# A change to a kernel

A Trainium2 kernel in Tile for eight cores. Each change is traced through the code before it is run; then its result is given, and at the end why.

## The inputs

From the reference program:

~~~python
kernel_name = 'mk_conv_preact_d2_conv_nchw512_53fb84'
~~~

The reference program's inputs, by name, type and shape, before any split over the cores:

~~~text
x: bfloat16 [8, 512, 64, 64]
L0_conv_w_q: bfloat16 [512, 512]
L0_conv_w_off1: bfloat16 [64]
L0_conv_b_off1: bfloat16 [64]
L0_conv_w_off2: bfloat16 [2, 64]
L0_conv_w_kv: bfloat16 [1024, 512]
L0_conv_w_out: bfloat16 [512, 512]
L0_conv_b_out: bfloat16 [512]
L1_conv_conv_w: bfloat16 [32, 512]
L1_conv_conv_b: bfloat16 [32]
L1_conv_dw_w: bfloat16 [32, 1, 3, 3]
L1_conv_dw_b: bfloat16 [32]
L1_conv_fc1_w: bfloat16 [256, 1024]
L1_conv_fc1_b: bfloat16 [256]
L1_conv_fc2_w: bfloat16 [1024, 256]
L1_conv_fc2_b: bfloat16 [1024]
L1_conv_de_w: bfloat16 [32, 1, 3, 3]
L1_conv_de_b: bfloat16 [32]
L1_conv_out_w: bfloat16 [512, 32]
L1_conv_out_b: bfloat16 [512]
~~~

## The kernel

This version passes the check below. Parts that the changes do not touch are left out, as marked.

~~~python
import contextlib
import numpy as np
from concourse import mybir, bass
from concourse.libnrt import (
    PhysicalAddress,
    get_dma_mask_from_physical,
    logical_to_physical_core_id,
)
BF = mybir.dt.bfloat16
F32 = mybir.dt.float32
U32 = mybir.dt.uint32
ACT = mybir.ActivationFunctionType
OP = mybir.AluOpType
AX = mybir.AxisListType
POOL = mybir.EngineType.Pool
NC_ = 8
GROUPS = [list(range(8))]
def input_shard_spec():
    return {}
class Plan:
    caps = {"xc": 5, "S": 2, "P": 4, "Z": 1, "rz": 3, "O": 2, "att": 2, "W": 1, "fo": 4}
    hop = 0.2
    comm = 4.8
    def __init__(self, nb, step):
        self.ops, self.frees = {}, {}
        for b in range(nb):
            self.sample(b, nb)
        for kind in ("Sp", "Zp", "Zl", "Op", "On", "T3p"):
            seq = [n for n in self.ops if n[0] == kind]
            for a, c in zip(seq, seq[1:]):
                self.ops[c][2].append(a)
        self.succ = {n: [] for n in self.ops}
        for n, o in self.ops.items():
            for d in o[2]:
                self.succ[d].append(n)
        level = {}
        for n in reversed(self.topo()):
            o = self.ops[n]
            level[n] = o[1] + o[4] + self.hop + max([level[c] for c in self.succ[n]], default=0.0)
        self.prio = {n: n[1] * step - level[n] for n in self.ops}
    def topo(self):
        nd = {n: len(o[2]) for n, o in self.ops.items()}
        out = [n for n, k in nd.items() if k == 0]
        for n in out:
            for c in self.succ[n]:
                nd[c] -= 1
                if nd[c] == 0:
                    out.append(c)
        return out
    def add(self, n, engine, length, deps, take=None, post=0.0, until=()):
        self.ops[n] = [engine, length, list(deps), take, post]
        if take:
            self.frees[take, n] = list(until)
    def sample(self, b, nb):
        def o(kind, *a):
            return (kind, b) + a
        add, R4 = self.add, range(4)
        add(o("X"), "SP", 0.6, [], "xc", 3.0, [o("T3e", t) for t in R4])
        for m in R4:
            for jt in range(2):
                add(o("Sp", m, jt), "PE", 0.29, [], "S", 0.0, [o("Se", m, jt)])
                take = ("P", 0.0, [o("Op", m), o("Zp", m)]) if jt == 0 else ()
                add(o("Se", m, jt), "ACT", 0.904, [o("Sp", m, jt)], *take)
            both = [o("Se", m, 0), o("Se", m, 1)]
            add(o("Zp", m), "PE", 0.55, both, "Z", 0.0, [o("Zl", m)])
            add(o("Zl", m), "ACT", 1.16, [o("Zp", m)], "rz", 0.0, [o("On", m)])
            add(o("Op", m), "PE", 0.55, both, "O", 0.0, [o("On", m)])
            take = ("att", 0.0, [o("Wp", t) for t in R4]) if m == 0 else ()
            add(o("On", m), "DVE", 0.61, [o("Op", m), o("Zl", m)], *take)
        for t in R4:
            add(o("Wp", t), "PE", 1.07, [o("On", m) for m in R4], "O", 0.0, [o("We", t)])
            add(o("We", t), "DVE", 0.67, [o("Wp", t), o("X")])
            add(o("sq", t), "DVE" if t % 2 else "ACT", 0.62, [o("We", t)])
        deps = [o(k, t) for k in ("We", "sq") for t in R4] + ([("T3s", b - 2, 0)] if b > 1 else [])
        add(o("Ws"), "Pool", 0.2, deps, None, self.comm)
        add(o("H1a"), "DVE", 0.14, [o("Ws")])
        add(o("H1p"), "PE", 0.1, [o("H1a")], "W", 0.0, [o("H2y")])
        add(o("H1e"), "DVE", 0.48, [o("H1p")])
        add(o("H1n"), "ACT", 0.34, [o("H1e")])
        add(o("H1c"), "DVE", 0.28, [o("H1n")])
        add(o("H2p"), "PE", 0.1, [o("H1c")])
        add(o("H2y"), "DVE", 0.07, [o("H2p")])
        add(o("H2q"), "PE", 0.53, [o("H1c")], "W", 0.0, [o("H2e")])
        add(o("H2e"), "DVE", 0.66, [o("H2q"), o("H2y")])
        add(o("H3p"), "PE", 0.66, [o("H2e")], "W", 0.0, [o("H3e")])
        add(o("H3e"), "DVE", 0.36, [o("H3p")])
        add(o("H4p"), "PE", 0.14, [o("H3e")], "W", 0.0, [o("H4e")])
        add(o("H4e"), "DVE", 0.17, [o("H4p")])
        add(o("H5p"), "PE", 0.5, [o("H4e")], "W", 0.0, [o("H5e")])
        add(o("H5e"), "DVE", 0.14, [o("H5p")])
        add(o("H5s"), "Pool", 0.2, [o("H5e")] + ([("T3s", 6, 0)] if b == nb - 1 else []), None, self.comm)
        add(o("T2a"), "DVE", 1.13, [o("H5s")])
        add(o("T2p"), "PE", 0.2, [o("T2a")], "W", 0.0, [o("T2e")])
        add(o("T2e"), "DVE", 0.81, [o("T2p")])
        for t in R4:
            gate = [("H1a", b + 1)] if b + 1 < nb else []
            add(o("T3p", t), "PE", 0.45, [o("T2e")] + gate, "O", 0.0, [o("T3e", t)])
            add(o("T3e", t), "DVE", 0.67, [o("T3p", t)], "fo", 0.0, [o("T3s", t)])
            add(o("T3s", t), "Pool", 0.25, [o("T3e", t)], None, 2.4)
    def order(self):
        owner, left = {}, {}
        for key, until in self.frees.items():
            left[key] = len(until)
            for n in until:
                owner.setdefault(n, []).append(key)
        nd = {n: len(o[2]) for n, o in self.ops.items()}
        ready = [n for n, k in nd.items() if k == 0]
        earliest = dict.fromkeys(self.ops, 0.0)
        engine = dict.fromkeys(("PE", "ACT", "DVE", "Pool", "SP"), 0.0)
        rings = {r: [] for r in self.caps}
        freed, last, out = {}, {}, []
        while len(out) < len(self.ops):
            best = None
            for n in ready:
                eng, _, _, take, _ = self.ops[n]
                t = max(engine[eng], earliest[n])
                if take and len(rings[take]) >= self.caps[take]:
                    t0 = freed.get((take, rings[take][-self.caps[take]]))
                    if t0 is None:
                        continue
                    t = max(t, t0)
                if best is None or (t, self.prio[n]) < best[:2]:
                    best = (t, self.prio[n], n)
            t, _, n = best
            eng, length, _, take, post = self.ops[n]
            ready.remove(n)
            out.append(n)
            if take:
                rings[take].append(n)
            engine[eng] = end = t + length
            for key in owner.get(n, ()):
                last[key] = max(last.get(key, 0.0), end + post + self.hop)
                left[key] -= 1
                if left[key] == 0:
                    freed[key] = last[key]
            for c in self.succ[n]:
                lat = post + (self.hop if self.ops[c][0] != eng else 0.0 if c[0] == n[0] else 0.13)
                earliest[c] = max(earliest[c], end + lat)
                nd[c] -= 1
                if nd[c] == 0:
                    ready.append(c)
        self.end = max(engine.values())
        return out
def kernel(tc, ins, outs):
# ... lines 145 to 150 left out
    tabs = [nc.dram_tensor(f"tab{m}", [8192, 64], BF) for m in range(4)]
# ... lines 152 to 157 left out
    for jt in range(2):
        for p in range(128):
            j = jt * 128 + p
            basep[p, jt, 0] = (j // 16) * 64.0 / 15.0 - 0.5
            basep[p, jt, 1] = (j % 16) * 64.0 / 15.0 - 0.5
    base_full = np.broadcast_to(basep[:, :, None, None, :], (128, 2, 4, 2, 2)).reshape(128, 32).copy()
    base_d = nc.inline_tensor(base_full)
    goff = np.zeros((128, 2, 4, 2), np.float32)
# ... lines 166 to 174 left out
    ):
        pa = stack.enter_context(tc.sbuf_pool(name="pa", bufs=1))
        wrk = pa
        nc.scalar.preload_act_table_set("natural_log_exp_and_others")
        def psS():
            return ps.tile([128, 1024], F32, name="S", tag="S")
        def psO():
            return ps.tile([128, 512], F32, name="O", tag="O")
        def psZ():
            return ps.tile([128, 512], F32, name="Z", tag="Z", bufs=1)
        def psW():
            return ps.tile([128, 512], F32, name="W", tag="W", bufs=1)
        ident_f = pa.tile([128, 128], F32, name="ident_f")
        nc.scalar.dma_start(out=ident_f[:], in_=ident_d[:])
        blk_f = cst.tile([128, 128], F32, name="blk_f")
        nc.scalar.dma_start(out=blk_f[:], in_=blk_d[:])
        xf = cst.tile([128, 4, 4096], BF, name="xf")
        xs = x[bass.ds(pid, 1)].rearrange("b (k p) h w -> p (b k) (h w)", p=128)
        wq_n = pa.tile([128, 4, 512], BF, name="wq_n")
        for k in range(4):
            for h in range(2):
                nc.sync.dma_start(out=xf[:, k, h * 2048 : h * 2048 + 2048], in_=xs[:, k, h * 2048 : h * 2048 + 2048])
        nc.sync.dma_start(out=wq_n[:], in_=ins["L0_conv_w_q"].rearrange("(t p) c -> p t c", p=128))
        woff1 = pa.tile([128, 1], F32, name="woff1")
        boff1 = pa.tile([128, 1], F32, name="boff1")
        w2b = pa.tile([128, 4], F32, name="w2b")
# ... lines 201 to 210 left out
        base_t = pa.tile([128, 32], F32, name="base_t")
        nc.sync.dma_start(out=base_t[:], in_=base_d[:])
        goff_t = pa.tile([128, 16], F32, name="goff_t")
        nc.sync.dma_start(out=goff_t[:], in_=goff_d[:])
        wkv_n = pa.tile([128, 8, 512], BF, name="wkv_n")
        nc.sync.dma_start(out=wkv_n[:], in_=ins["L0_conv_w_kv"].rearrange("(t p) c -> p t c", p=128))
        wo_n = pa.tile([128, 4, 512], BF, name="wo_n")
        nc.sync.dma_start(out=wo_n[:], in_=ins["L0_conv_w_out"].rearrange("(t p) c -> p t c", p=128))
        convw_n = pa.tile([32, 512], BF, name="convw_n")
        nc.sync.dma_start(out=convw_n[:], in_=ins["L1_conv_conv_w"])
        outw_n = pa.tile([128, 4, 32], BF, name="outw_n")
# ... lines 222 to 224 left out
        f1_n = pa.tile([128, 2, 160], BF, name="f1_n")
# ... lines 226 to 228 left out
        f2a_n = pa.tile([128, 256], BF, name="f2a_n")
        f2b_n = pa.tile([32, 256], BF, name="f2b_n")
        nc.sync.dma_start(out=f2a_n[:], in_=ins["L1_conv_fc2_w"][bass.ds(n0, 128), :])
        nc.sync.dma_start(out=f2b_n[:], in_=ins["L1_conv_fc2_w"][bass.ds(n1, 32), :])
        mask = cst.tile([128, 1], F32, name="mask")
        nc.sync.dma_start(out=mask[:], in_=msk_d[bass.ds(pid, 1), :].rearrange("o p -> p o"))
        f2brow = cst.tile([128, 160], BF, name="f2brow")
# ... lines 236 to 238 left out
        dwb = cst.tile([32, 1], F32, name="dwb")
        nc.gpsimd.dma_start(out=dwb[:], in_=ins["L1_conv_dw_b"].unsqueeze(1))
        dww = pa.tile([128, 9], BF, name="dww")
# ... lines 242 to 245 left out
        dew = pa.tile([128, 9], BF, name="dew")
        outb = cst.tile([128, 4], F32, name="outb")
        bout = cst.tile([128, 4], F32, name="bout")
        f1b = cst.tile([128, 2], F32, name="f1b")
        convb = cst.tile([32, 1], F32, name="convb")
        deb = cst.tile([32, 1], BF, name="deb")
# ... lines 252 to 260 left out
        ident = cst.tile([128, 128], BF, name="ident")
        nc.vector.tensor_copy(ident[:], ident_f[:])
        blk2_f = cst.tile([128, 128], F32, name="blk2_f")
        nc.vector.tensor_scalar(blk2_f[:], blk_f[:], 1.0 / 4096.0, None, op0=OP.mult)
        ones = cst.tile([128, 64], BF, name="ones")
        nc.gpsimd.memset(ones[:], 1.0)
        wkvT = pa.tile([128, 4, 1024], BF, name="wkvT")
        woT = cst.tile([128, 4, 512], BF, name="woT")
        flip = [0]
        def evac(dst, src):
            flip[0] ^= 1
            if flip[0]:
                nc.vector.tensor_copy(dst, src)
            else:
                nc.scalar.copy(dst, src)
        def transpose_weight(dst, src, t0):
            pt = ps.tile([128, 2048], BF, name="TS", tag="S")
            for k in range(4):
                for t in range(4):
                    nc.tensor.transpose(
                        pt[:, k * 512 + t * 128 : k * 512 + t * 128 + 128],
                        src[:, t0 + t, k * 128 : k * 128 + 128],
                        ident[:],
                    )
# ... lines 285 to 290 left out
        for i in range(10):
            c0 = 512 * (i % 4) + (2048 if i >= 6 else 0)
            nc.tensor.matmul(warm[:], lhsT=ident[:], rhs=xf[:, 3, c0 : c0 + 512], start=True, stop=True)
        wqp = ps.tile([128, 2048], BF, name="TS", tag="S")
        for k in range(4):
# ... lines 296 to 299 left out
        NB = 5
        st_b = pa.tile([128, 4, NB, 6], F32, name="st_b")
        mv = cst.tile([128, 4, 2], F32, name="mv")
        sa = cst.tile([128, 4], F32, name="sa")
        sq = cst.tile([128, 4], F32, name="sq")
        ND = NB * 512
        for k in range(4):
            for s in range(NB):
                nc.vector.bn_stats(st_b[:, k, s, :], xf[:, k, s * 512 : s * 512 + 512])
            junk = pa.tile([128, 4096 - ND], BF, name="junk", bufs=1)
            nc.scalar.activation(junk[:], xf[:, k, ND:], ACT.Copy, accum_out=sa[:, k : k + 1])
            junk2 = pa.tile([128, 4096 - ND], BF, name="junk2", tag="junk", bufs=1)
            nc.scalar.activation(junk2[:], xf[:, k, ND:], ACT.Square, accum_out=sq[:, k : k + 1])
            nc.vector.bn_aggr(mv[:, k, :], st_b[:, k].rearrange("p s d -> p (s d)"))
        me = cst.tile([128, 2, 4], F32, name="me")
        tmp4 = cst.tile([128, 4], F32, name="tmp4")
        f = ND / 4096.0
        nc.vector.tensor_tensor(tmp4[:], mv[:, :, 0], mv[:, :, 0], op=OP.mult)
        nc.vector.tensor_tensor(tmp4[:], tmp4[:], mv[:, :, 1], op=OP.add)
        nc.vector.tensor_scalar(sa[:], sa[:], 1.0 / 4096.0, None, op0=OP.mult)
        nc.vector.tensor_scalar(sq[:], sq[:], 1.0 / 4096.0, None, op0=OP.mult)
        nc.vector.scalar_tensor_tensor(me[:, 0, :], mv[:, :, 0], f, sa[:], op0=OP.mult, op1=OP.add)
        nc.vector.scalar_tensor_tensor(me[:, 1, :], tmp4[:], f, sq[:], op0=OP.mult, op1=OP.add)
        def group_norm(me_ap, ab, eps, wrk):
            pg = psW()
            nc.tensor.matmul(pg[:, 0:8], lhsT=blk_f[:], rhs=me_ap, start=True, stop=True)
            gs = wrk.tile([128, 2, 4], F32, name="gs")
            nc.vector.tensor_copy(gs[:].rearrange("p a b -> p (a b)"), pg[:, 0:8])
            t1 = wrk.tile([128, 4], F32, name="t1")
            nc.vector.tensor_tensor(t1[:], gs[:, 0, :], gs[:, 0, :], op=OP.mult)
            nc.vector.scalar_tensor_tensor(t1[:], gs[:, 1, :], eps, t1[:], op0=OP.add, op1=OP.subtract)
            nc.scalar.activation(t1[:], t1[:], ACT.Ln)
            nc.scalar.activation(ab[:, 0, :], t1[:], ACT.Exp, scale=-0.5)
            nc.vector.scalar_tensor_tensor(ab[:, 1, :], gs[:, 0, :], -1.0, ab[:, 0, :], op0=OP.mult, op1=OP.mult)
            return gs
        ab1 = cst.tile([128, 2, 4], F32, name="ab1")
        cwT = cst.tile([128, 4, 32], BF, name="cwT")
        cb = cst.tile([128, 4], F32, name="cb")
        owp = cst.tile([128, 4, 512], BF, name="owp")
        f1a = cst.tile([128, 256], BF, name="f1a")
        f1e = cst.tile([32, 256], BF, name="f1e")
        f2T = cst.tile([128, 2, 160], BF, name="f2T")
        tap = pa.tile([128, 4], F32, name="tap")
        nc.gpsimd.memset(tap[:], 0.0)
        ktab = {(0, 0): 1, (1, 0): 2, (1, 1): 0}
        for dy in range(2):
            for dx in range(2):
                s = dy * 2 + dx
                for py in range(2):
                    for px in range(2):
                        if (py, dy) in ktab and (px, dx) in ktab:
                            ti = ktab[(py, dy)] * 3 + ktab[(px, dx)]
                            nc.gpsimd.tensor_copy(
# ... lines 353 to 355 left out
        diag = cst.tile([128, 9, 32], BF, name="diag")
# ... lines 357 to 363 left out
        cws = [cst.tile([128, 4, 64], BF, name=f"cws{i}") for i in range(2)]
        for i in range(2):
            nc.gpsimd.memset(cws[i][:], 0.0)
        ybz = [cst.tile([128, 1], F32, name=f"ybz{i}") for i in range(2)]
        for i in range(2):
            nc.gpsimd.memset(ybz[i][:], 0.0)
        ypad = [cst.tile([128, 10, 66], BF, name=f"ypad{i}") for i in range(2)]
        ystk = [cst.tile([128, 4, 32], BF, name=f"ystk{i}") for i in range(2)]
# ... lines 372 to 374 left out
        def prep_rest():
            pt = ps.tile([128, 512], BF, name="T", tag="W", bufs=1)
# ... lines 377 to 379 left out
            ow_rep = pa.tile([128, 4, 4, 32], BF, name="ow_rep")
            nc.vector.tensor_copy(ow_rep[:], outw_n[:].unsqueeze(2).broadcast_to([128, 4, 4, 32]))
            pt = ps.tile([128, 512], BF, name="T", tag="W", bufs=1)
            for t in range(4):
                nc.tensor.transpose(pt[:, t * 128 : t * 128 + 128], ow_rep[:, t].rearrange("p s c -> p (s c)"), ident[:])
            ow4 = pa.tile([128, 512], BF, name="ow4")
# ... lines 386 to 392 left out
            for ph in range(4):
                nc.vector.tensor_scalar(owp[:, ph, :], ow4[:], tap[:, ph : ph + 1], None, op0=OP.mult)
            pt = ps.tile([128, 512], BF, name="T", tag="W", bufs=1)
            for t in range(2):
                nc.tensor.transpose(pt[:, t * 128 : t * 128 + 128], f1_n[:, t, 0:128], ident[:])
                nc.tensor.transpose(pt[0:32, 256 + t * 128 : 256 + t * 128 + 128], f1_n[:, t, 128:160], ident[:])
            nc.vector.tensor_copy(f1a[:], pt[:, 0:256])
            nc.vector.tensor_scalar(f1e[:], pt[0:32, 256:512], mask[0:32, :], None, op0=OP.mult)
            pt = ps.tile([128, 512], BF, name="T", tag="W", bufs=1)
            for t in range(2):
# ... lines 403 to 407 left out
            nc.vector.tensor_copy(f2T[:, :, 0:128], ptv[:, :, 0:128])
            nc.vector.tensor_scalar(f2T[:, :, 128:160], ptv[:, :, 128:160], mask[:], None, op0=OP.mult)
            nc.vector.tensor_scalar(f2brow[:, 128:160], f2brow[:, 128:160], mask[:], None, op0=OP.mult)
        kvT = pa.tile([128, 2, 512], BF, name="kvT")
        kvf = pa.tile([128, 4, 256], BF, name="kvf")
        qcs = [cst.tile([128, 8, 512], BF, name=f"qc{m}") for m in range(4)]
        qts, gats = {}, {}
        def q_table(m, tbs, first=False):
            if 0 in tbs:
                qts[m] = pa.tile([128, 32, 128], BF, name="qt", bufs=4)
            qt = qts[m]
            tv = tabs[m][:].rearrange("(p t g) c -> p (t g c)", p=128, g=2)
            for tb in tbs:
                pS = psS()
                for t in range(8):
                    tt = tb * 8 + t
                    for k in range(4):
                        nc.tensor.matmul(
                            pS[:, t * 128 : t * 128 + 128],
                            lhsT=xf[:, k, tt::32],
                            rhs=wqs[:, k, m * 128 : m * 128 + 128],
                            start=(k == 0),
# ... lines 430 to 448 left out
                if tb % 2 or tb > 1:
                    lo, hi = (0 if tb == 1 else tb * 1024), tb * 1024 + 1024
                    nc.sync.dma_start(out=tv[:, lo:hi], in_=qt[:].rearrange("p t c -> p (t c)")[:, lo:hi])
        def q_gather(m):
            gat = pa.tile([128, 2, 2, 2, 3, 64], BF, name="gat", bufs=4)
            for jt in range(2):
                for g in range(2):
                    for r in range(2):
                        q = ((jt * 4 + m) * 2 + g) * 2 + r
                        nc.gpsimd.indirect_dma_start(
                            gat[:, jt, g, r].rearrange("p a c -> p (a c)"),
                            None,
                            tabs[m][:],
                            bass.IndirectOffsetOnAxis(ap=idx[:, q : q + 1], axis=0),
                        )
            gats[m] = gat
        def q_sum(m, jts=(0, 1)):
            gat = gats[m]
            for jt in jts:
                q0 = (jt * 4 + m) * 2
                wv = wc[:, q0 : q0 + 2].rearrange("p g r c -> p (g r) c").unsqueeze(3).broadcast_to([128, 4, 2, 64])
                pr = pa.tile([128, 2, 4, 64], BF, name="pr", bufs=2)
# ... lines 471 to 476 left out
                h2 = pa.tile([128, 2, 2, 64], BF, name="h2", bufs=2)
# ... lines 478 to 484 left out
        def q_feats(m):
            pt = ps.tile([128, 512], BF, name="T", tag="W", bufs=1)
            for jt in range(2):
                nc.tensor.transpose(
                    pt[:, jt * 128 : jt * 128 + 128], kvT[:, jt, m * 128 : m * 128 + 128], ident[:]
                )
            nc.vector.tensor_copy(kvf[:, m, :], pt[:, 0:256])
        qss = {}
        def q_turn(m, half):
            if half == 0:
                qss[m] = pa.tile([128, 8, 512], BF, name="qs", bufs=2)
            qv = qss[m][:].rearrange("c r (p t) -> c t (r p)", t=32)
            pt = ps.tile([128, 2048], BF, name="TS", tag="S")
            for tt in range(16):
                nc.tensor.transpose(pt[:, tt * 128 : tt * 128 + 128], qts[m][:, half * 16 + tt, :], ident[:])
            cp = nc.vector.tensor_copy if m % 2 else nc.scalar.copy
            for tb in range(2 * half, 2 * half + 2):
                cp(
                    qv[:, tb * 8 : tb * 8 + 8, :],
                    pt[:, (tb % 2) * 1024 : (tb % 2) * 1024 + 1024].rearrange("c (t p) -> c t p", t=8),
                )
        def q_send(m, cc):
            cc.remote_dma_broadcast_einops(qcs[m][:], qss[m][:], remote_sem=cc.sems[m], rearrange="R P S F -> S P R F")
        kv_mine = cst.tile([128, 4, 512], BF, name="kv_mine")
        kpart = pa.tile([128, 1024], F32, name="kpart")
        pkv = {}
        def kv_part(m):
# ... lines 512 to 514 left out
            if m == 2 or m == 3:
                pk = psS()
                ks = (0, 1, 2) if m == 2 else (3,)
            for jt in range(2):
                nc.tensor.matmul(
# ... lines 520 to 541 left out
            if m == 2:
                nc.scalar.mul(kpart[:], pk[:], 0.125)
            else:
                nc.vector.scalar_tensor_tensor(
                    kv_mine[:, :, 0:256],
# ... lines 547 to 552 left out
        wqs = pa.tile([128, 4, 512], BF, name="wqs")
        nm2 = pa.tile([128, 4, 2], BF, name="nm2")
        bqr = pa.tile([128, 4], F32, name="bqr")
        brep = pa.tile([128, 512], F32, name="brep")
        bq = pa.tile([128, 4], F32, name="bq")
        nmf = pa.tile([128, 4], F32, name="nmf")
        xds = xf[:].rearrange("p k (h w) -> p k h w", w=64)
        tg = pa.tile([128, 4, 256], F32, name="tg")
        with tc.manual_schedule():
            gs1 = group_norm(me[:].rearrange("p a b -> p (a b)"), ab1, 1e-5, pa)
            for i in range(5):
                nc.tensor.matmul(warm[:], lhsT=ident[:], rhs=xf[:, 3, i * 512 : i * 512 + 512], start=True, stop=True)
            for k in range(4):
                src = wqp[:, k * 512 : k * 512 + 512]
                if k >= 2:
                    nc.scalar.activation(wqs[:, k, :], src, ACT.Copy, scale=ab1[:, 0, k : k + 1])
                else:
                    nc.vector.tensor_scalar(wqs[:, k, :], src, ab1[:, 0, k : k + 1], None, op0=OP.mult)
            nc.vector.tensor_scalar(nmf[:], gs1[:, 0, :], -1.0, None, op0=OP.mult)
            nc.vector.tensor_copy(nm2[:, :, 0], nmf[:])
            nc.vector.tensor_tensor(nm2[:, :, 1], nmf[:], nm2[:, :, 0], op=OP.subtract)
# ... lines 574 to 597 left out
            nc.vector.tensor_reduce(
                out=bqr[:], in_=pbq[:, 0:8].rearrange("p (m t) -> p m t", t=2), op=OP.add, axis=AX.X
            )
            nc.vector.tensor_scalar(bq[:], bqr[:], woff1[:], boff1[:], op0=OP.mult, op1=OP.add)
# ... lines 602 to 609 left out
        seen = pa.tile([1, 4, 8], BF, name="seen")
        with (
            tc.collective(replica_groups=GROUPS, shared_outs=[t[:] for t in qcs], sems=4) as cc,
            tc.manual_schedule(),
        ):
            q_table(0, [0], first=True)
            po = psW()
            for jt in range(2):
                for m in range(4):
                    c0 = (jt * 4 + m) * 4
                    nc.tensor.matmul(
                        po[:, c0 : c0 + 4], lhsT=tg[:, m, jt * 128 : jt * 128 + 128], rhs=w2b[:], start=True, stop=True
                    )
            off = pa.tile([128, 32], F32, name="off")
            th = nc.scalar.activation(off[:], po[:, 0:32], ACT.Tanh)
            pl = nc.scalar.preload_act_table_set("natural_log_exp_and_others")
            tc.add_manual_dep(
# ... lines 627 to 631 left out
            pp = pa.tile([128, 32], F32, name="pp")
            nc.vector.scalar_tensor_tensor(pp[:], off[:], 4.0 * 64.0 / 15.0, base_t[:], op0=OP.mult, op1=OP.add)
            fl = pa.tile([128, 32], F32, name="fl")
            nc.vector.tensor_scalar(fl[:], pp[:], -0.5, 0.0, op0=OP.add, op1=OP.max)
            nc.vector.tensor_scalar(fl[:], fl[:], 62.0, 8388608.0, op0=OP.min, op1=OP.add)
            nc.vector.tensor_scalar(fl[:], fl[:], -8388608.0, None, op0=OP.add)
            flv = fl[:].rearrange("p (q d) -> p q d", d=2)
            idf = pa.tile([128, 16, 2], F32, name="idf")
            nc.vector.scalar_tensor_tensor(idf[:, :, 0], flv[:, :, 0], 64.0, flv[:, :, 1], op0=OP.mult, op1=OP.add)
            nc.vector.scalar_tensor_tensor(idf[:, :, 0], idf[:, :, 0], 2.0, goff_t[:], op0=OP.mult, op1=OP.add)
            nc.vector.tensor_scalar(idf[:, :, 1], idf[:, :, 0], 128.0, None, op0=OP.add)
            idx = pa.tile([128, 32], U32, name="idx")
            nc.vector.tensor_copy(idx[:], idf[:].rearrange("p a b -> p (a b)"))
            q_table(0, [1, 2, 3])
            q_gather(0)
            wt = pa.tile([128, 2, 32], F32, name="wt")
            nc.vector.tensor_tensor(wt[:, 0, :], fl[:], pp[:], op=OP.subtract)
            nc.vector.tensor_scalar(wt[:, 1, :], wt[:, 0, :], 1.0, None, op0=OP.add)
            wneg = pa.tile([128, 2, 32], F32, name="wneg")
            nc.vector.tensor_scalar(wneg[:], wt[:], -1.0, None, op0=OP.mult)
            nc.vector.tensor_tensor(wt[:], wt[:], wneg[:], op=OP.max)
            nc.vector.tensor_scalar(wt[:], wt[:], -1.0, 1.0, op0=OP.mult, op1=OP.add)
            nc.vector.tensor_scalar(wt[:], wt[:], 0.0, None, op0=OP.max)
            wtv = wt[:].rearrange("p n (q d) -> p n q d", d=2)
            wc = pa.tile([128, 16, 2, 2], BF, name="wc")
# ... lines 657 to 671 left out
            for m in (0, 2):
                for half in range(2):
                    q_turn(m, half)
                    q_turn(m + 1, half)
                q_send(m, cc)
                q_send(m + 1, cc)
                if m == 0:
                    q_sum(2)
# ... lines 680 to 688 left out
            for m in range(4):
                cc.wait_inc(cc.sems[m], 16, acquire=[qcs[m][:]])
        xkv = xf[:].rearrange("p m (b n) -> p m b n", n=512)
        with (
            tc.collective(replica_groups=GROUPS, shared_outs=[xf[:]], sems=4) as cc,
            tc.manual_schedule(),
        ):
            for m in range(4):
                if m > 1:
                    nc.gpsimd.tensor_copy(seen[:, m, :], xkv[0:1, m - 2, :, 0])
                cc.remote_dma_broadcast_einops(
                    xkv[:, m], kv_mine[:, m, :], remote_sem=cc.sems[m], repeat="R p f -> S p R f"
                )
                cc.wait_inc(cc.sems[m], 16, acquire=[xkv[:, m]])
            transpose_weight(woT, wo_n, 0)
            prep_rest()
        stack.close()
        wrk = stack.enter_context(tc.sbuf_pool(name="pb", bufs=2, reuse_waits="tile"))
        NST = 7
        stg = [wrk.tile([128, 7, 512], BF, name=f"stg{i}", bufs=1) for i in range(NST)]
        yas = [wrk.tile([128, 8, 64], F32, name=f"ya{i}", bufs=1) for i in range(2)]
        salls = [wrk.tile([128, 8, 8], F32, name=f"sall{i}", bufs=1) for i in range(8)]
        T = {}
        odma, copied = [], {}
        NB = Plan.caps
        def after(later, earlier, why):
            tc.add_manual_dep(
                later.ins,
                earlier.ins.name,
                mybir.DependencyInfo(mybir.DependencyClass.Sync, mybir.DependencyReason.DATA),
                reason=why,
            )
        def X(b):
            T["x", b] = xc = wrk.tile([128, 4, 512], BF, name="xc", bufs=NB["xc"])
            nc.sync.dma_start(
                out=xc[:], in_=x[b].rearrange("(k p) h w -> p k (h w)", p=128)[:, :, bass.ds(pid * 512, 512)]
            )
        def Sp(b, m, jt):
            T["S", b, m, jt] = pS = psS()
            for h in range(2):
                nc.tensor.matmul(
                    pS[:, h * 512 : h * 512 + 512],
                    lhsT=xkv[64 * h : 64 * h + 64, m, b, jt * 128 : jt * 128 + 128],
                    rhs=qcs[m][64 * h : 64 * h + 64, b, :],
                    start=True,
                    stop=True,
                )
        def Se(b, m, jt):
            if jt == 0:
                T["P", b, m] = wrk.tile([128, 2, 2, 512], BF, name="P", bufs=NB["P"])
            P, pS = T["P", b, m], T.pop(("S", b, m, jt))
            nc.scalar.activation(P[:, jt].rearrange("p a b -> p (a b)"), pS[:], ACT.Exp)
        def Zp(b, m):
            T["Z", b, m] = pZ = psZ()
            P = T["P", b, m]
            for jt in range(2):
                for h in range(2):
                    nc.tensor.matmul(
                        pZ[64 * h : 64 * h + 64, :],
                        lhsT=ones[:],
                        rhs=P[:, jt, h, :],
                        start=(jt == 0),
                        stop=(jt == 1),
                    )
        def Zl(b, m):
            pZ = T.pop(("Z", b, m))
            lz = wrk.tile([128, 512], F32, name="lz", bufs=1)
            nc.scalar.activation(lz[:], pZ[:], ACT.Ln)
            T["rz", b, m] = rz = wrk.tile([128, 512], F32, name="rz", bufs=NB["rz"])
            nc.scalar.activation(rz[:], lz[:], ACT.Exp, scale=-1.0)
        def Op(b, m):
            T["O", b, m] = pO = psO()
            P = T["P", b, m]
            for jt in range(2):
                for h in range(2):
                    v0 = 256 + jt * 128 + h * 64
                    nc.tensor.matmul(
                        pO[64 * h : 64 * h + 64, :],
                        lhsT=xkv[:, m, b, v0 : v0 + 64],
                        rhs=P[:, jt, h, :],
                        start=(jt == 0),
                        stop=(jt == 1),
                    )
        def On(b, m):
            if m == 0:
                T["att", b] = wrk.tile([128, 4, 512], BF, name="att", bufs=NB["att"])
            pO, rz = T.pop(("O", b, m)), T.pop(("rz", b, m))
            nc.vector.tensor_tensor(T["att", b][:, m, :], pO[:], rz[:], op=OP.mult)
        def Wp(b, ot):
            T["w", b, ot] = pw = psO()
            for m in range(4):
                nc.tensor.matmul(
                    pw[:],
                    lhsT=woT[:, m, ot * 128 : ot * 128 + 128],
                    rhs=T["att", b][:, m, :],
                    start=(m == 0),
                    stop=(m == 3),
                )
        def We(b, ot):
            if ("st", b) not in T:
                T["st", b] = wrk.tile([128, 2, 4], F32, name="st")
# ... lines 790 to 795 left out
                op0=OP.add,
                op1=OP.add,
                accum_out=T["st", b][:, 0, ot : ot + 1],
            )
        def sq(b, ot):
            x2, acc = T["x", b][:, ot, :], T["st", b][:, 1, ot : ot + 1]
            jk = wrk.tile([128, 512], BF, name=f"jk{ot % 2}", bufs=1)
            if ot % 2 == 0:
                nc.scalar.activation(jk[:], x2, ACT.Square, accum_out=acc)
            else:
                nc.vector.scalar_tensor_tensor(jk[:], x2, 1.0, x2, op0=OP.mult, op1=OP.mult, accum_out=acc)
        def Ws(b):
            sall = salls[b]
            cc.remote_dma_broadcast_einops(
                sall[:], T["st", b][:].rearrange("p a b -> p (a b)"), remote_sem=cc.sems[b], repeat="R p f -> S p R f"
            )
            for d in copied.get((b - 2, 0), ()):
                after(cc.last_trigger, d, "slots free")
            cc.wait_inc(cc.sems[b], 16, acquire=[sall[:]])
        def H1a(b):
            T["me", b] = me2 = wrk.tile([128, 8], F32, name="me2")
            nc.vector.tensor_reduce(out=me2[:], in_=salls[b][:].rearrange("p r f -> p f r"), op=OP.add, axis=AX.X)
        def H1p(b):
            T["pg", b] = pg = psW()
            nc.tensor.matmul(pg[:, 0:8], lhsT=blk2_f[:], rhs=T["me", b][:], start=True, stop=True)
        def H1e(b):
            pg = T["pg", b]
            T["gs", b] = gs = wrk.tile([128, 2, 4], F32, name="gs")
            nc.vector.tensor_copy(gs[:].rearrange("p a b -> p (a b)"), pg[:, 0:8])
            T["t1", b] = t1 = wrk.tile([128, 4], F32, name="t1")
            nc.vector.tensor_tensor(t1[:], gs[:, 0, :], gs[:, 0, :], op=OP.mult)
            nc.vector.scalar_tensor_tensor(t1[:], gs[:, 1, :], 1e-5, t1[:], op0=OP.add, op1=OP.subtract)
        def H1n(b):
            t1 = T["t1", b]
            T["rstd", b] = rstd = wrk.tile([128, 4], F32, name="rstd")
            nc.scalar.activation(t1[:], t1[:], ACT.Ln)
            nc.scalar.activation(rstd[:], t1[:], ACT.Exp, scale=-0.5)
        def H1c(b):
            rstd, gs, cw = T["rstd", b], T["gs", b], cws[b % 2]
            T["nm", b] = nm = wrk.tile([128, 4], BF, name="nm")
            nc.vector.scalar_tensor_tensor(nm[:], gs[:, 0, :], -1.0, rstd[:], op0=OP.mult, op1=OP.mult)
            nc.vector.tensor_tensor(cw[:, :, 0:32], cwT[:], rstd[:].unsqueeze(2).broadcast_to([128, 4, 32]), op=OP.mult)
        def H2p(b):
            pg, nm = T["pg", b], T["nm", b]
            for k in range(4):
                nc.tensor.matmul(
                    pg[0:32, 8:9], lhsT=cwT[:, k, :], rhs=nm[:, k : k + 1], start=(k == 0), stop=(k == 3)
                )
        def H2y(b):
            nc.vector.tensor_tensor(ybz[b % 2][0:32, :], T.pop(("pg", b))[0:32, 8:9], convb[:], op=OP.add)
        def H2q(b):
            T["py", b] = py = psW()
            for k in range(4):
                c0 = 64 * (k % 2)
                nc.tensor.matmul(
                    py[c0 : c0 + 64, :],
                    lhsT=cws[b % 2][:, k, :],
                    rhs=T["x", b][:, k, :],
                    start=(k < 2),
                    stop=(k >= 2),
                )
        def H2e(b):
            py = T.pop(("py", b))
            nc.vector.tensor_scalar(
                ypad[b % 2][:, 1:9, 1:65], py[:].rearrange("p (h w) -> p h w", w=64), ybz[b % 2][:], None, op0=OP.add
            )
        def H3p(b):
# ... lines 863 to 866 left out
            for i, (ky, kx) in enumerate(taps):
                nr = 5 if ky == 0 else 4
                nc.tensor.matmul(
                    pdv[:, 0:nr, :],
# ... lines 871 to 875 left out
        def H3e(b):
            pd = T.pop(("pd", b))
            T["ydc", b] = ydc = wrk.tile([32, 160], BF, name="ydc")
            nc.vector.tensor_scalar(ydc[:, 0:128], pd[0:32, 0:128], dwb[:], None, op0=OP.add)
            nc.vector.tensor_copy(ydc[:, 128:160], pd[0:32, 128:160])
        def H4p(b):
            ydc = T["ydc", b]
            T["pt", b] = pt = ps.tile([128, 512], BF, name="T", tag="W", bufs=1)
            nc.tensor.transpose(pt[:, 0:32], ydc[:, 0:128], ident[0:32, 0:32])
            nc.tensor.transpose(pt[0:32, 32:64], ydc[:, 128:160], ident[0:32, 0:32])
        def H4e(b):
            pt = T.pop(("pt", b))
            T["yd", b] = yd = wrk.tile([128, 2, 32], BF, name="yd")
            nc.vector.tensor_copy(yd[:, 0, :], pt[:, 0:32])
            nc.vector.tensor_copy(yd[0:32, 1, :], pt[0:32, 32:64])
        def H5p(b):
            yd = T["yd", b]
            T["p1", b] = p1 = psW()
            for t in range(2):
                c0 = t * 128
                nc.tensor.matmul(
                    p1[:, t * 32 : t * 32 + 32], lhsT=f1a[:, c0 : c0 + 128], rhs=yd[:, 0, :], start=True, stop=False
                )
                nc.tensor.matmul(
                    p1[:, t * 32 : t * 32 + 32], lhsT=f1e[:, c0 : c0 + 128], rhs=yd[0:32, 1, :], start=False, stop=True
                )
        def H5e(b):
            T["y1", b] = y1 = wrk.tile([128, 64], F32, name="y1")
            nc.vector.tensor_copy(y1[:], T.pop(("p1", b))[:, 0:64])
        def H5s(b):
            ya = yas[b % 2]
            cc.remote_dma_broadcast_einops(ya[:], T["y1", b][:], remote_sem=cc.sems[8 + b], repeat="R p f -> S p R f")
            if b == 7:
                for d in copied[6, 0]:
                    after(cc.last_trigger, d, "slots free")
            cc.wait_inc(cc.sems[8 + b], 16, acquire=[ya[:]])
        def T2a(b):
            ysum = wrk.tile([128, 64], F32, name="ysum")
            nc.vector.tensor_reduce(out=ysum[:], in_=yas[b % 2][:].rearrange("p r f -> p f r"), op=OP.add, axis=AX.X)
            T["yr", b] = yr = wrk.tile([128, 2, 4, 32], BF, name="yr")
            for t in range(2):
                nc.vector.tensor_scalar(
                    yr[:, t],
                    ysum[:, t * 32 : t * 32 + 32].unsqueeze(1).broadcast_to([128, 4, 32]),
                    f1b[:, t : t + 1],
                    None,
                    op0=OP.add,
                )
        def T2p(b):
            yr = T["yr", b]
            T["p2", b] = p2 = psW()
            for t in range(2):
                nc.tensor.matmul(
                    p2[:, 0:160],
                    lhsT=yr[:, t].rearrange("p s c -> p (s c)"),
                    rhs=f2T[:, t, :],
                    start=(t == 0),
                    stop=(t == 1),
                )
        def T2e(b):
            yk = ystk[b % 2]
            p2v = T.pop(("p2", b))[:, 0:160].rearrange("p (h w) -> p h w", w=32)
            fbv = f2brow[:].rearrange("p (h w) -> p h w", w=32)
            for s in range(4):
                dy, dx = s // 2, s % 2
                sl = slice(32 * s, 32 * s + 32)
                nc.vector.tensor_tensor(
                    yk[sl, :, 0 : 32 - dx], p2v[sl, dy : dy + 4, dx:32], fbv[sl, dy : dy + 4, dx:32], op=OP.add
                )
        def T3p(b, ot):
            T["pf", b, ot] = pf = psO()
            pfv = pf[:].rearrange("p (a u b v) -> p u v a b", a=4, u=2, b=32, v=2)
            for ph in range(4):
                nc.tensor.matmul(
                    pfv[:, ph // 2, ph % 2],
                    lhsT=owp[:, ph, ot * 128 : ot * 128 + 128],
                    rhs=ystk[b % 2][:],
                    start=True,
                    stop=True,
                )
        def T3e(b, ot):
            T["fo", b, ot] = fo = wrk.tile([128, 512], BF, name="fo", bufs=NB["fo"])
            nc.vector.scalar_tensor_tensor(
                fo[:], T.pop(("pf", b, ot))[:], cb[:, ot : ot + 1], T["x", b][:, ot, :], op0=OP.add, op1=OP.add
            )
        def T3s(b, ot):
            fo = T.pop(("fo", b, ot))
            piece = 4 * b + ot
            sg = stg[piece % NST]
            sem = cc.sems[16 + piece]
            for arm in tc.SwitchCoreId([POOL], n=256):
                me_, n4 = arm.logical % 8, arm.node_id_4
                first = arm.logical - me_
                phys = [
                    PhysicalAddress.from_phys(logical_to_physical_core_id((first + r) % 128, n4, trn_type="TRN2"))
                    for r in range(8)
                ]
                masks = [get_dma_mask_from_physical(p.phys % 128, phys[0].phys % 128) for p in phys]
                if me_ == 0:
                    cc.wait_inc(sem, sum(bin(v).count("1") for v in masks[1:]), acquire=[sg[:]])
                else:
                    cc.remote_dma(
                        sg[:, me_ - 1],
                        fo[:],
                        remote_sem=sem,
                        pid=phys[0].pnc,
                        routing_id=arm.pa.rid,
                        dma_engine_mask=masks[me_],
                    )
            ov = oc_view[b, ot * 128 : ot * 128 + 128, :]
            for c0, c1 in ((0, 1), (1, 4), (4, 8)):
                src = sg[:, c0 - 1 : c1 - 1].rearrange("p r n -> p (r n)") if c0 else fo[:]
                d = nc.sync.dma_start(out=ov[:, c0 * 512 : c1 * 512], in_=src, cond=(pid == 0))
                if len(odma) >= 3:
                    after(d, odma[-3], "few output copies in flight")
                odma.append(d)
            copied[b, ot] = odma[-2:]
        work = dict(
            X=X, Sp=Sp, Se=Se, Zp=Zp, Zl=Zl, Op=Op, On=On, Wp=Wp, We=We, sq=sq, Ws=Ws, H1a=H1a, H1p=H1p, H1e=H1e,
            H1n=H1n, H1c=H1c, H2p=H2p, H2y=H2y, H2q=H2q, H2e=H2e, H3p=H3p, H3e=H3e, H4p=H4p, H4e=H4e, H5p=H5p,
            H5e=H5e, H5s=H5s, T2a=T2a, T2p=T2p, T2e=T2e, T3p=T3p, T3e=T3e, T3s=T3s,
        )
        bufs = [t[:] for t in salls + yas + stg]
        with (
            tc.collective(replica_groups=GROUPS, shared_outs=bufs, sems=48) as cc,
            tc.manual_schedule(),
        ):
            for kind, *at in Plan(8, 16.0).order():
                work[kind](*at)
~~~

## The check

Each version is built for the chip and then run in the instruction-level simulator with its race detector on. The run must end, and the outputs must be finite and agree with the reference within bounds. A version can fail by a data race, a semaphore race, a deadlock, NaN or inf, wrong values, a read of memory that it has not written, or a refusal by the build. The simulator fills memory that was never written with NaN and refuses most reads of bytes that still belong to an earlier tile. Tile gives a tile its slot at its first write; tiles of one tag take their slots in the order in which the code first writes them, while other ready work may be reordered; a deadlock over slots is found when the kernel is built.

## Change 1, to the kernel above

~~~diff
--- before.py
+++ after.py
@@ -20,7 +20,8 @@
 class Plan:
     caps = {"xc": 5, "S": 2, "P": 4, "Z": 1, "rz": 3, "O": 2, "att": 2, "W": 1, "fo": 4}
     hop = 0.2
-    comm = 4.8
+    comm = 6.5
+    turn = {"Sp": 1, "Zp": 2, "Op": 2, "H2q": 3}
     def __init__(self, nb, step):
         self.ops, self.frees = {}, {}
         for b in range(nb):
@@ -58,20 +59,20 @@
         add(o("X"), "SP", 0.6, [], "xc", 3.0, [o("T3e", t) for t in R4])
         for m in R4:
             for jt in range(2):
-                add(o("Sp", m, jt), "PE", 0.29, [], "S", 0.0, [o("Se", m, jt)])
+                add(o("Sp", m, jt), "PE", 0.27, [], "S", 0.0, [o("Se", m, jt)])
                 take = ("P", 0.0, [o("Op", m), o("Zp", m)]) if jt == 0 else ()
                 add(o("Se", m, jt), "ACT", 0.904, [o("Sp", m, jt)], *take)
             both = [o("Se", m, 0), o("Se", m, 1)]
-            add(o("Zp", m), "PE", 0.55, both, "Z", 0.0, [o("Zl", m)])
+            add(o("Zp", m), "PE", 0.53, both, "Z", 0.0, [o("Zl", m)])
             add(o("Zl", m), "ACT", 1.16, [o("Zp", m)], "rz", 0.0, [o("On", m)])
-            add(o("Op", m), "PE", 0.55, both, "O", 0.0, [o("On", m)])
+            add(o("Op", m), "PE", 0.53, both, "O", 0.0, [o("On", m)])
             take = ("att", 0.0, [o("Wp", t) for t in R4]) if m == 0 else ()
             add(o("On", m), "DVE", 0.61, [o("Op", m), o("Zl", m)], *take)
         for t in R4:
-            add(o("Wp", t), "PE", 1.07, [o("On", m) for m in R4], "O", 0.0, [o("We", t)])
+            add(o("Wp", t), "PE", 1.05, [o("On", m) for m in R4], "O", 0.0, [o("We", t)])
             add(o("We", t), "DVE", 0.67, [o("Wp", t), o("X")])
             add(o("sq", t), "DVE" if t % 2 else "ACT", 0.62, [o("We", t)])
-        deps = [o(k, t) for k in ("We", "sq") for t in R4] + ([("T3s", b - 2, 0)] if b > 1 else [])
+        deps = [o(k, t) for k in ("We", "sq") for t in R4] + ([("T3s", b - 2, 0)] if 1 < b < 7 else [])
         add(o("Ws"), "Pool", 0.2, deps, None, self.comm)
         add(o("H1a"), "DVE", 0.14, [o("Ws")])
         add(o("H1p"), "PE", 0.1, [o("H1a")], "W", 0.0, [o("H2y")])
@@ -88,12 +89,12 @@
         add(o("H4e"), "DVE", 0.17, [o("H4p")])
         add(o("H5p"), "PE", 0.5, [o("H4e")], "W", 0.0, [o("H5e")])
         add(o("H5e"), "DVE", 0.14, [o("H5p")])
-        add(o("H5s"), "Pool", 0.2, [o("H5e")] + ([("T3s", 6, 0)] if b == nb - 1 else []), None, self.comm)
+        add(o("H5s"), "Pool", 0.2, [o("H5e")], None, self.comm)
         add(o("T2a"), "DVE", 1.13, [o("H5s")])
         add(o("T2p"), "PE", 0.2, [o("T2a")], "W", 0.0, [o("T2e")])
         add(o("T2e"), "DVE", 0.81, [o("T2p")])
         for t in R4:
-            gate = [("H1a", b + 1)] if b + 1 < nb else []
+            gate = [("H1a", b + 1)] if b < 6 else []
             add(o("T3p", t), "PE", 0.45, [o("T2e")] + gate, "O", 0.0, [o("T3e", t)])
             add(o("T3e", t), "DVE", 0.67, [o("T3p", t)], "fo", 0.0, [o("T3s", t)])
             add(o("T3s", t), "Pool", 0.25, [o("T3e", t)], None, 2.4)
@@ -108,12 +109,14 @@
         earliest = dict.fromkeys(self.ops, 0.0)
         engine = dict.fromkeys(("PE", "ACT", "DVE", "Pool", "SP"), 0.0)
         rings = {r: [] for r in self.caps}
-        freed, last, out = {}, {}, []
+        freed, last, out, tiling = {}, {}, [], 0
         while len(out) < len(self.ops):
             best = None
             for n in ready:
                 eng, _, _, take, _ = self.ops[n]
                 t = max(engine[eng], earliest[n])
+                if eng == "PE" and self.turn.get(n[0], 0) != tiling:
+                    t += 0.1
                 if take and len(rings[take]) >= self.caps[take]:
                     t0 = freed.get((take, rings[take][-self.caps[take]]))
                     if t0 is None:
@@ -123,6 +126,8 @@
                     best = (t, self.prio[n], n)
             t, _, n = best
             eng, length, _, take, post = self.ops[n]
+            if eng == "PE":
+                tiling = self.turn.get(n[0], 0)
             ready.remove(n)
             out.append(n)
             if take:
@@ -708,6 +713,7 @@
         stg = [wrk.tile([128, 7, 512], BF, name=f"stg{i}", bufs=1) for i in range(NST)]
         yas = [wrk.tile([128, 8, 64], F32, name=f"ya{i}", bufs=1) for i in range(2)]
         salls = [wrk.tile([128, 8, 8], F32, name=f"sall{i}", bufs=1) for i in range(8)]
+        late = [xkv[:, m, 0:7, :] for m in range(4)] + [q[:, 0:7, :] for q in qcs]
         T = {}
         odma, copied = [], {}
         NB = Plan.caps
@@ -809,7 +815,7 @@
             cc.remote_dma_broadcast_einops(
                 sall[:], T["st", b][:].rearrange("p a b -> p (a b)"), remote_sem=cc.sems[b], repeat="R p f -> S p R f"
             )
-            for d in copied.get((b - 2, 0), ()):
+            for d in copied.get((b - 2, 0), ()) if b < 7 else ():
                 after(cc.last_trigger, d, "slots free")
             cc.wait_inc(cc.sems[b], 16, acquire=[sall[:]])
         def H1a(b):
@@ -905,9 +911,6 @@
         def H5s(b):
             ya = yas[b % 2]
             cc.remote_dma_broadcast_einops(ya[:], T["y1", b][:], remote_sem=cc.sems[8 + b], repeat="R p f -> S p R f")
-            if b == 7:
-                for d in copied[6, 0]:
-                    after(cc.last_trigger, d, "slots free")
             cc.wait_inc(cc.sems[8 + b], 16, acquire=[ya[:]])
         def T2a(b):
             ysum = wrk.tile([128, 64], F32, name="ysum")
@@ -961,7 +964,7 @@
         def T3s(b, ot):
             fo = T.pop(("fo", b, ot))
             piece = 4 * b + ot
-            sg = stg[piece % NST]
+            sg = stg[piece % NST][:] if b < 6 else late[piece - 24]
             sem = cc.sems[16 + piece]
             for arm in tc.SwitchCoreId([POOL], n=256):
                 me_, n4 = arm.logical % 8, arm.node_id_4
@@ -972,10 +975,10 @@
                 ]
                 masks = [get_dma_mask_from_physical(p.phys % 128, phys[0].phys % 128) for p in phys]
                 if me_ == 0:
-                    cc.wait_inc(sem, sum(bin(v).count("1") for v in masks[1:]), acquire=[sg[:]])
+                    cc.wait_inc(sem, sum(bin(v).count("1") for v in masks[1:]), acquire=[sg])
                 else:
                     cc.remote_dma(
-                        sg[:, me_ - 1],
+                        sg[:, me_ - 1, :],
                         fo[:],
                         remote_sem=sem,
                         pid=phys[0].pnc,
@@ -984,7 +987,7 @@
                     )
             ov = oc_view[b, ot * 128 : ot * 128 + 128, :]
             for c0, c1 in ((0, 1), (1, 4), (4, 8)):
-                src = sg[:, c0 - 1 : c1 - 1].rearrange("p r n -> p (r n)") if c0 else fo[:]
+                src = sg[:, c0 - 1 : c1 - 1, :].rearrange("p r n -> p (r n)") if c0 else fo[:]
                 d = nc.sync.dma_start(out=ov[:, c0 * 512 : c1 * 512], in_=src, cond=(pid == 0))
                 if len(odma) >= 3:
                     after(d, odma[-3], "few output copies in flight")
@@ -995,7 +998,7 @@
             H1n=H1n, H1c=H1c, H2p=H2p, H2y=H2y, H2q=H2q, H2e=H2e, H3p=H3p, H3e=H3e, H4p=H4p, H4e=H4e, H5p=H5p,
             H5e=H5e, H5s=H5s, T2a=T2a, T2p=T2p, T2e=T2e, T3p=T3p, T3e=T3e, T3s=T3s,
         )
-        bufs = [t[:] for t in salls + yas + stg]
+        bufs = [t[:] for t in salls + yas + stg + qcs] + [xf[:]]
         with (
             tc.collective(replica_groups=GROUPS, shared_outs=bufs, sems=48) as cc,
             tc.manual_schedule(),
~~~

### Trace

1. Hunks in order.
   - `comm` becomes 6.5 and a `turn` table is added. Plan costs only.
   - The lengths of `Sp`, `Zp`, `Op` and `Wp` shrink slightly. Plan only.
   - `Ws(7)` loses its plan dependency on `("T3s", 5, 0)`.
   - `H5s(7)` loses `("T3s", 6, 0)`.
   - The `T3p` gate on `H1a(b+1)` stays only for b < 6, so `T3p(6)` loses it.
   - `order()` adds 0.1 when the PE tiling changes.
   - `late` holds eight views: `xkv[:, m, 0:7, :]` for pieces 24-27 and `qcs[m][:, 0:7, :]` for pieces 28-31.
   - `Ws` adds "slots free" edges only for b < 7, and `H5s(7)` adds none.
   - `T3s` lands pieces 24-31 in `late`, and the slices gain a third index.
   - `shared_outs` gains the four `qcs` tiles and `xf`.

2. Does `order()` still finish, and is its list free of slot cycles? `tiling` starts at 0 and is set only when a PE op is chosen. `self.turn.get(n[0], 0)` exists for every kind. The 0.1 changes only `t`. An op that takes a full ring is still skipped while `freed.get(...)` is None, so every taker is emitted after all ops that free its slot. Dependencies were only removed, so no cycle was added to the graph. `T3p(6, t)` still needs `T2e(6)`, and the chain over `T3p` still puts (6,3) before (7,0). All cores run the same list, so no Pool queue differs in order from a peer's.

3. Shapes of the new operands. `xkv` is `p m (b n)` with n=512, so `xkv[:, m, 0:7, :]` is [128,7,512] with row step 512. `qcs[m]` is [128,8,512], so its view is also [128,7,512]. `sg[:, me_ - 1, :]` for me_ = 1..7 takes slots 0..6 and is [128,512], like `fo`. The copies take `sg[:, 0:3, :]` and `sg[:, 3:7, :]`, whose rows are contiguous and merge into 1536 and 2048 elements; the output ranges 512:2048 and 2048:4096 match. The index `late[piece - 24]` runs 0..7 over eight entries. `stg[...][:]` is an access pattern, as `acquire=[sg]` needs. No tile is added, so SBUF use does not grow.

4. `stg` now serves pieces 0..23. Piece p reuses the slot of p-7. The last is piece 23 (b=5, ot=3) over piece 16 (b=4, ot=0). Can a sender write it before core 0 has copied piece 16? A sender's `T3p(5)` is gated by `H1a(6)`, which needs core 0's `Ws(6)`. That trigger carries `after(cc.last_trigger, d, "slots free")` for `copied[4, 0]`. These are the two copies that read piece 16's slots, and each copy waits for `odma[-3]`, so every older copy has completed too. Piece 16 + 7 = 23 is exactly covered. A middle case: pieces 12-15 (b=3) reuse 5-8, and `Ws(4)` waits for `copied[2, 0]`, piece 8. The edges dropped from `Ws(7)` and `H5s(7)` protected pieces 24-31 in `stg`, which no longer land there.

5. Pieces 24-27 overwrite core 0's `xkv` samples 0..6. Are its reads over? The readers are `Sp(b)` (`lhsT=xkv[...]`) and `Op(b)` (`lhsT=xkv[:, m, b, v0...]`). A sender reaches `T3s(6, 0)` through `T3e`, `T3p`, `T2e(6)`, `T2a(6)` and `wait_inc(cc.sems[14], 16)`. That count is full only when core 0's `y1(6)` has arrived. Core 0 makes `y1(6)` after `H1a(6)`, after its own `Ws(6)`, after `We(6, *)`, after `Wp(6, *)`, which reads `att` from `On(6, 0..3)`, which needs `Op(6, 0..3)`. The plan chains keep all `Op` and `Sp` in sample order on the PE, and the Trainium skill's TensorE page states that MATMULs start and complete in program order. So every `Sp` and `Op` of samples 0..6 is complete before that broadcast leaves. Sample 7 lies outside `0:7`, so `Sp(7)` and `Op(7)`, which can still be running, touch other bytes.

6. Pieces 28-31 overwrite `qcs[m][:, 0:7, :]`. The only reader is `rhs=qcs[m][64*h:..., b, :]` in `Sp`. Sending `T3s(7)` needs core 0's `y1(7)`, later than step 5's point. Every `Sp` of samples 0..6 is finished. This closes by the same chain with a sample to spare.

7. The removed waits also ordered other buffers. `yas[b % 2]` is the one shared pair left. `H5s(7)` lands in `yas[1]`, last read by `T2a(5)` on each receiver. Formerly `Ws(7)` followed `T3s(5, 0)`, which follows `T2a(5)`. Does anything still hold it? A sender's `H5s(7)` needs `H1a(7)`, hence the receiver's `Ws(7)`, hence its DVE ops `We(7, *)`, `sq(7, 1)` and `sq(7, 3)`. It remains to place `T2a(5)` against these in the DVE list. From the end of `sq(5)`, the plan adds about 6.5 for `Ws`, roughly 4 to 5 for the lengths of the H chain, and 6.5 for `H5s`, near 18 with the hops left out. Per sample, ACT has 8×0.904 + 4×1.16 + 2×0.62 + 0.34 = 13.5. PE has 2.16 + 2.12 + 2.12 + 4.2 + about 2 for the H and T2 ops + 1.8 for `T3p` = about 14.5, plus tiling turns. `sq(7, 3)` therefore falls about 28 or more after `sq(5, 3)`, some 10 behind `T2a(5)`, and `order()` picks the smaller `t` first.

8. Is that list order enough on the chip? `manual_schedule` keeps the order written, and the ScalarE/VectorE/GpSimdE queues are strict FIFO. `Ws(7)` waits on the completion of DVE work behind `T2a(5)`. So the read is ordered before the broadcast that lets peers send `H5s(7)`. For `yas[0]`, `H5s(6)` after `T2a(4)` is still held by `Ws(6)` depending on `T3s(4, 0)`. `salls` has one tile per sample and needs nothing.

9. Semaphores. `cc.sems[16 + piece]` is unique for each piece, `cc.sems[b]` and `cc.sems[8 + b]` for each sample, 48 in all. No wait can be met by another increment.

10. Can core 0's `wait_inc` for piece 24 hang if it stands before some `Op(7, m)`? Tile could order a later `xkv` read behind the acquire, but the wait is met by peers whose piece 24 depends only on exchange `H5s(6)` and earlier work, all earlier in the shared list. If `Op(7, m)` stands before it, Pool waits for PE work that needs nothing from that wait. Neither way closes a cycle.

11. `xf` and `qcs` in `shared_outs` while being read inside the block: their contents came from earlier collectives, each closed by `cc.wait_inc(..., acquire=...)` before this block. Entry happens after those earlier writes; the reads inside the block rest on steps 5 and 6. The second collective also reads `xkv` (`seen`) within a block that shares `xf`. The Trainium skill does not say how a builder treats such a read before an acquire; nothing printed makes one a write of the bytes. `H3p` is partly left out, but the change does not touch it.

12. Weighing. No certain fault was met. The riskiest new access is the remote write of piece 24 into core 0's `xkv[:, 0, 0:7, :]`, closed by `cc.wait_inc(cc.sems[8 + b], 16, acquire=[ya[:]])` with b=6 on the sender. The next is `yas[1]` in `H5s(7)`, held now by plan order alone and closed by the DVE position of `T2a(5)`. Should either fail, a data race would come first. The forecast is a pass.

Verdict before the run: it passes the check (chance of passing: 82 in 100).

### Result

The version failed with a data race.

~~~text
concourse.bass_interp.WorkerRaceCondition: Worker process crashed during simulation: 1 (exit code 1), 2 (exit code 1), 3 (exit code 1), 4 (exit code 1), 5 (exit code 1), 6 (exit code 1), 7 (exit code 1), 8 (exit code 1)
Worker 1 raised bass_rust.RaceCondition: Multi-core race on ya1_1494: prior op issued by core 0, current op issued by core 2 (detected on core 0)
WRITE(ya1_1494) without proper synchronization with prior op READ(ya1_1494) which is core 0 DVE instruction #357, but this WRITE is only synchronized with core 0 DVE instructions through #343.
Prior Instruction I-8349 : DVE TensorReduce wait:S[DMAHOSTGEN2_88]>=176 out=[dt.float32@ysum_8348_set:[[64, 128], [1, 64]]] in=[dt.float32@ya1_1494_set:[[512, 128], [1, 64], [64, 8]]] op=AluOpType.add axis=AxisListType.X  update:S[DVE_88]++1 layer=timed_kernel
Current Instruction I-8365 :  PL RemoteDMABroadcastHostgenTriggerAnt wait:S[DVE_88]>=361 out=[dt.float32@ya1_1494_set:[[512, 128], [1, 512]]] in=[dt.float32@y1_8360_set:[[64, 128], [1, 64]]] contiguous_bytes=256 remote_sem=116 remote_sem_name=collective_15_88 local_sem_update=SyncUpdate(sync_type='semaphore', id=170, ant_name='DMAHOSTGEN1_88', update_mode='sem-add-imm', update_value=16, update_reg=None) src_stride_d=0 src_stride_i=262144 src_stride_j=0 dst_stride_s=256 dst_stride_i=262144 dst_stride_j=0 dim_i=128 dim_j=1 dst_shared=False cce=0 cce_dtype=0 replica_group_size=8 port_peer_only=Fa [cut]
Prior Instruction Traceback:
File "kernel.py", line 1007, in kernel
work[kind](*at)
File "kernel.py", line 917, in T2a
nc.vector.tensor_reduce(out=ysum[:], in_=yas[b % 2][:].rearrange("p r f -> p f r"), op=OP.add, axis=AX.X)
Current Instruction Traceback:
File "kernel.py", line 1007, in kernel
work[kind](*at)
~~~

## Trying a fix

Core 0's DVE #357 is `T2a` reading `yas[1]`. Core 2's current instruction broadcasts `y1` with `collective_15`, so it is `H5s(7)`, and the reader is `T2a(5)`. The write is ordered only after core 0's DVE #343, fourteen instructions short. The message is cut after that instruction's fields. Dropping `("T3s", 5, 0)` and the `copied[5, 0]` edges from `Ws(7)` set this off. They placed `T2a(5)` before the exchange that `H1a(7)` awaits. The DVE position assumed in step 7 does not hold: its estimate starts at `sq(5)`, yet `Ws(5)` also waits for `T3s(3, 0)`. Every receiver must finish `T2a(5)` before sending `Ws(7)`. A plan dependency and a real edge supply that without another buffer. `H5s(6)` keeps its cover through `Ws(6)`.

~~~diff
--- before.py
+++ after.py
@@ -73,5 +73,6 @@
             add(o("We", t), "DVE", 0.67, [o("Wp", t), o("X")])
             add(o("sq", t), "DVE" if t % 2 else "ACT", 0.62, [o("We", t)])
-        deps = [o(k, t) for k in ("We", "sq") for t in R4] + ([("T3s", b - 2, 0)] if 1 < b < 7 else [])
+        deps = [o(k, t) for k in ("We", "sq") for t in R4]
+        deps += [("T3s", b - 2, 0)] if 1 < b < 7 else [("T2a", 5)] if b == 7 else []
         add(o("Ws"), "Pool", 0.2, deps, None, self.comm)
         add(o("H1a"), "DVE", 0.14, [o("Ws")])
@@ -816,4 +817,6 @@
                 sall[:], T["st", b][:].rearrange("p a b -> p (a b)"), remote_sem=cc.sems[b], repeat="R p f -> S p R f"
             )
+            if b == 7:
+                after(cc.last_trigger, T["ya", 5], "sums read")
             for d in copied.get((b - 2, 0), ()) if b < 7 else ():
                 after(cc.last_trigger, d, "slots free")
@@ -915,5 +918,7 @@
         def T2a(b):
             ysum = wrk.tile([128, 64], F32, name="ysum")
-            nc.vector.tensor_reduce(out=ysum[:], in_=yas[b % 2][:].rearrange("p r f -> p f r"), op=OP.add, axis=AX.X)
+            T["ya", b] = nc.vector.tensor_reduce(
+                out=ysum[:], in_=yas[b % 2][:].rearrange("p r f -> p f r"), op=OP.add, axis=AX.X
+            )
             T["yr", b] = yr = wrk.tile([128, 2, 4, 32], BF, name="yr")
             for t in range(2):
~~~

Each core's `Ws(7)` trigger now waits for its own `T2a(5)`, and a peer's `H5s(7)` follows `H1a(7)`, which needs that broadcast, so the reported write is ordered. The old `T3s(5, 0)` dependency already implied `T2a(5)`, so no cycle arises, and no space is added. What remains is the manual edge from a DVE instruction to the trigger, and a fault hidden in the `late` landings over `xkv` and `qcs`. Those landings check out, so a pass is likely. Chance of passing: 84 in 100.

The patched version passed the check.

The run confirms that ordering `T2a(5)` before `Ws(7)` removes the report and that no second fault hid behind it; the patched version was not run on a chip. It cures the fault. The plan entry and the edge were not tested apart. The run does not show that the wait of `Ws(5)` for `T3s(3, 0)` is what upset the estimate of step 7. The message is cut inside the fields of the current instruction, not after them. `Ws(7)` gives up its freedom to pass `T2a(5)`, though not that to pass `T3s(5, 0)` and its copies. "Every receiver must finish" holds only while `yas` has two tiles.

## Why change 1 failed

The rule, from the message, is that a remote write must be ordered after the receiver's own earlier read. A peer's place in the shared list does not supply that: the trigger's wait on DVE counts its own core's work.

Before the change, `Ws(7)` followed `T3s(5, 0)` and `copied[5, 0]`, which come after `T2a(5)`.

Core 0 would have to lag through that read while its statistics travel and the peer runs its whole head chain; not run. No run on a chip shows the harm, but nothing in the program orders the write after the read.

The trace in hindsight. Step 7 found the right pair but set the statistics of sample 7 "some 10 behind" `T2a(5)` from per-sample sums. Step 8 then stated as fact that "`Ws(7)` waits on the completion of DVE work behind `T2a(5)`", and step 12 called the pair "closed by the DVE position". No list position was traced. `order()` picks by smallest `t`, so attention work of sample 7 can run ahead while sample 5's exchange is in flight. The printed code offered a better test: after the cut, no `after` edge or data dependency leads from `T2a(5)` to `Ws(7)`. The patched version adds exactly that edge.

Step 4 says every older copy has completed. With three copies per piece, `odma[-3]` links only copies of the same kind, and `copied` keeps the last two, so no such wait covers piece 16's own `fo` copy. The `stg` conclusion survives.

Step 10 lets Pool stop at `wait_inc`. By default it executes nothing; later accesses to the acquired buffer wait.

To carry over. When a change removes a slots-free edge from a broadcast, list every other buffer whose reuse it also ordered, and require an ordered path, made of waits and in-order queues, from each receiver's last read to the next remote write. A queue position counts once it is read from the list; one estimated from a planner's durations does not.
